# Three-round GNN kernel: half-block layer pipeline over shared PSUM banks, reordered adjacency blocks, first normalisation on the vector engine, last store on the sync queue

A Trainium2 kernel in raw Bass, reviewed for correctness before it was run.

## The reference

~~~python
import numpy as np
import jax
import jax.numpy as jnp
def _softmax(x, axis=-1):
    return jax.nn.softmax(x, axis=axis)
def _gelu(x):
    return jax.nn.gelu(x, approximate=True)
def _silu(x):
    return jax.nn.silu(x)
def _sigmoid(x):
    return jax.nn.sigmoid(x)
def _layernorm(x, axis=-1, eps=1e-05):
    m = jnp.mean(x, axis=axis, keepdims=True)
    v = jnp.var(x, axis=axis, keepdims=True)
    return (x - m) / jnp.sqrt(v + eps)
def _scatter_add(tgt, idx, src, axis=0):
    return tgt.at[idx].add(src)
def _segment_sum(src, seg, n):
    return jax.ops.segment_sum(src, seg, n)
kernel_name = 'mk_adj_preln_d1_adj_r2_6c22e1'
def setup_inputs(seed: int=0):
    np.random.seed(seed)
    _w = jnp.asarray
    def _rec_inputs():
        import jax
        import jax.numpy as jnp
        _gk = jax.random.key(seed)
        x = -0.000929 + 1 * jax.random.normal(jax.random.fold_in(_gk, 1), (4096, 128), jnp.float32)
        _a = jax.random.bernoulli(jax.random.fold_in(_gk, 2), 0.000488281, (4096, 4096))
        _a = jnp.logical_or(_a, jnp.swapaxes(_a, -1, -2))
        _a = jnp.logical_or(_a, jnp.eye(4096, dtype=bool))
        _af = _a.astype(jnp.float32)
        _af = _af * jax.random.uniform(jax.random.fold_in(_gk, 3), (4096, 4096), jnp.float32, 0.05, 1)
        adj = _af
        return (x, adj)
    x, adj = _rec_inputs()
    def _L0_gnn_setup():
        import jax, jax.numpy as jnp
        import numpy as np
        NEG_SLOPE = 0.01
        N_U, N_V = (4096, 4096)
        U_F, V_F = (128, 128)
        HIDS = [128, 128]
        NUM_ROUNDS = 3
        def _glorot(key, fan_in, fan_out):
            lim = np.sqrt(6.0 / (fan_in + fan_out)).astype(np.float32)
            return jax.random.uniform(key, (fan_in, fan_out), jnp.float32, -lim, lim)
        def _mlp(x, W1, b1, W2, b2, W3, b3):
            a = jax.nn.leaky_relu
            x = a(x @ W1 + b1, NEG_SLOPE)
            x = a(x @ W2 + b2, NEG_SLOPE)
            return a(x @ W3 + b3, NEG_SLOPE)
        key = jax.random.key(seed)
        ks = jax.random.split(key, 12)
        inp = {'u_node_feats': jax.random.normal(ks[0], (N_U, U_F), jnp.float32), 'v_node_feats': jax.random.normal(ks[1], (N_V, V_F), jnp.float32), 'uv_adj_mat': jax.random.uniform(ks[2], (N_V, N_U), jnp.float32), 'vu_adj_mat': jax.random.uniform(ks[3], (N_U, N_V), jnp.float32)}
        dims_uv = [U_F] + HIDS + [V_F]
        dims_vu = [V_F] + HIDS + [U_F]
        k = 4
        for tag, dims in (('uv', dims_uv), ('vu', dims_vu)):
            for i in range(3):
                inp[f'{tag}_W{i + 1}'] = _glorot(ks[k], dims[i], dims[i + 1])
                k += 1
                inp[f'{tag}_b{i + 1}'] = jnp.zeros((dims[i + 1],), jnp.float32)
        return inp
    _L0_gnn_all = _L0_gnn_setup()
    _L0_gnn_in = {k: v for k, v in _L0_gnn_all.items() if k in ('v_node_feats', 'uv_W1', 'uv_b1', 'uv_W2', 'uv_b2', 'uv_W3', 'uv_b3', 'vu_W1', 'vu_b1', 'vu_W2', 'vu_b2', 'vu_W3', 'vu_b3')}
    del _L0_gnn_all
    return {'x': x, 'adj': adj, 'L0_gnn_v_node_feats': _L0_gnn_in['v_node_feats'], 'L0_gnn_uv_W1': _L0_gnn_in['uv_W1'], 'L0_gnn_uv_b1': _L0_gnn_in['uv_b1'], 'L0_gnn_uv_W2': _L0_gnn_in['uv_W2'], 'L0_gnn_uv_b2': _L0_gnn_in['uv_b2'], 'L0_gnn_uv_W3': _L0_gnn_in['uv_W3'], 'L0_gnn_uv_b3': _L0_gnn_in['uv_b3'], 'L0_gnn_vu_W1': _L0_gnn_in['vu_W1'], 'L0_gnn_vu_b1': _L0_gnn_in['vu_b1'], 'L0_gnn_vu_W2': _L0_gnn_in['vu_W2'], 'L0_gnn_vu_b2': _L0_gnn_in['vu_b2'], 'L0_gnn_vu_W3': _L0_gnn_in['vu_W3'], 'L0_gnn_vu_b3': _L0_gnn_in['vu_b3']}
def reference(x, adj, L0_gnn_v_node_feats, L0_gnn_uv_W1, L0_gnn_uv_b1, L0_gnn_uv_W2, L0_gnn_uv_b2, L0_gnn_uv_W3, L0_gnn_uv_b3, L0_gnn_vu_W1, L0_gnn_vu_b1, L0_gnn_vu_W2, L0_gnn_vu_b2, L0_gnn_vu_W3, L0_gnn_vu_b3):
    import jax
    import jax.numpy as jnp
    def _L0_gnn_ref(u_node_feats, v_node_feats, uv_adj_mat, vu_adj_mat, uv_W1, uv_b1, uv_W2, uv_b2, uv_W3, uv_b3, vu_W1, vu_b1, vu_W2, vu_b2, vu_W3, vu_b3):
        import jax, jax.numpy as jnp
        import numpy as np
        NEG_SLOPE = 0.01
        N_U, N_V = (4096, 4096)
        U_F, V_F = (128, 128)
        HIDS = [128, 128]
        NUM_ROUNDS = 3
        def _glorot(key, fan_in, fan_out):
            lim = np.sqrt(6.0 / (fan_in + fan_out)).astype(np.float32)
            return jax.random.uniform(key, (fan_in, fan_out), jnp.float32, -lim, lim)
        def _mlp(x, W1, b1, W2, b2, W3, b3):
            a = jax.nn.leaky_relu
            x = a(x @ W1 + b1, NEG_SLOPE)
            x = a(x @ W2 + b2, NEG_SLOPE)
            return a(x @ W3 + b3, NEG_SLOPE)
        u, v = (u_node_feats, v_node_feats)
        for _ in range(NUM_ROUNDS):
            v = _mlp(uv_adj_mat @ u, uv_W1, uv_b1, uv_W2, uv_b2, uv_W3, uv_b3)
            u = _mlp(vu_adj_mat @ v, vu_W1, vu_b1, vu_W2, vu_b2, vu_W3, vu_b3)
        return v
    h = jnp.maximum(_layernorm(x, axis=-1), 0.0)
    x = x + _L0_gnn_ref(h, L0_gnn_v_node_feats, adj, adj, L0_gnn_uv_W1, L0_gnn_uv_b1, L0_gnn_uv_W2, L0_gnn_uv_b2, L0_gnn_uv_W3, L0_gnn_uv_b3, L0_gnn_vu_W1, L0_gnn_vu_b1, L0_gnn_vu_W2, L0_gnn_vu_b2, L0_gnn_vu_W3, L0_gnn_vu_b3)
    return x
_drawn_inputs = setup_inputs
def setup_inputs(seed=0):
    import zlib
    import numpy as np
    out = dict(_drawn_inputs(seed))
    spreads = {'L0_gnn_uv_b1': (0.0, 0.294),
     'L0_gnn_uv_b2': (0.0, 0.1),
     'L0_gnn_uv_b3': (0.0, 0.1),
     'L0_gnn_vu_b1': (0.0, 0.1),
     'L0_gnn_vu_b2': (0.0, 0.1),
     'L0_gnn_vu_b3': (0.0, 0.1)}
    factors = {}
    for name, (base, spread) in spreads.items():
        noise = np.random.default_rng([zlib.crc32(name.encode()), seed]).standard_normal(out[name].shape)
        drawn = base * np.exp(spread * noise) if base else spread * noise
        out[name] = jnp.asarray(drawn.astype(out[name].dtype))
    for name, factor in factors.items():
        out[name] = (out[name] * factor).astype(out[name].dtype)
    return out
~~~

## The kernel before

This version passed the check below.

~~~python
import concourse.bass as bass
from concourse import mybir
from contextlib import ExitStack
F32 = mybir.dt.float32
F32R = mybir.dt.float32r
ALU = mybir.AluOpType
ACT = mybir.ActivationFunctionType
P = 128
KT = 4
B = KT * P
RAW = 4
SPLIT = 5
LAG = 2
AHEAD = 2
TUNE = (1.3, 3.0, 5.0, 0.5)
SLOPE = 0.01
EPS = 1e-5
LAST = 5
def sweep_blocks(NB):
    def first_sweep(i):
        upper = [(i, j, 1, None) for j in range(i + 1, NB)]
        lower = [(i, j, 1, 2) for j in range(i)]
        row = []
        while upper or lower:
            if upper:
                row.append(upper.pop(0))
            if lower and (len(lower) > 1 or not upper):
                row.append(lower.pop(0))
        return row + [(i, i, 1, 2)]
    blocks = [(i, j, 1, None) for j in range(2, NB) for i in (0, 1)]
    blocks += [(0, 1, 1, None), (1, 1, 1, 2), (0, 0, 1, 2), (1, 0, 1, 2)]
    for i in range(2, NB):
        blocks += first_sweep(i)
    for p in (2, 4):
        up = [(i, j, p, p + 1) for i in range(NB - 2, -1, -1) for j in range(NB - 1, i, -1)]
        down = [(i, j, p + 1, p + 2 if p + 2 <= LAST else None) for i in range(NB) for j in range(i + 1)]
        up.insert(0, up.pop(2))
        down.insert(0, down.pop(2))
        blocks += up + down
    return blocks
def plan(blocks, NB):
    PRODUCT, LAYER, TO_LAYER1, TO_NEXT, TO_Y = 2.6, 0.9, TUNE[0], TUNE[1], TUNE[2]
    LOAD, SPLIT_TIME, EARLY = 2.92, 2.6, TUNE[3]
    need, rows, seen = {}, {}, {}
    for t, (i, j, p, q) in enumerate(blocks):
        for kind, r in (("lead", p), ("trail", q)):
            if r:
                need[(r, i)] = need.get((r, i), 0) + 1
                rows[(kind, r, i)] = rows.get((kind, r, i), 0) + 1
    known = {(0, j): 4.0 + 4.0 * ((j - 2) % NB) for j in range(NB)}
    order, jobs, waiting, splits = [], [], [], {}
    slot, ready, loaded = {}, {}, []
    groups, open_groups = {}, {"lead": [], "trail": []}
    bank_free = {"lead": [(0, None), (1, None)], "trail": [(0, None), (1, None)]}
    todo = {("lead", t) for t in range(len(blocks))} | {("trail", t) for t in range(len(blocks)) if blocks[t][3]}
    done = set()
    layer_done = [0, 0, 0]
    now = 0.0
    arriving = []
    def take_slot(k, at):
        t = len(slot)
        if t == len(blocks):
            return
        start = max(loaded[-1] if loaded else 2.0, ready[t - RAW] + 2.0 if t >= RAW else 0.0)
        loaded.append(start + LOAD)
        ready[t] = max(loaded[-1], at, ready[t - 1] if t else 0.0) + SPLIT_TIME
        slot[t] = k
        arriving.append((max(at, loaded[t]), t))
    def put_splits():
        while arriving and (arriving[0][0] <= now + EARLY or ready[arriving[0][1]] <= now + 0.1):
            splits.setdefault(len(order) - 1, []).append(arriving.pop(0)[1])
    def key_of(kind, t):
        i, _, p, q = blocks[t]
        return (kind, p if kind == "lead" else q, i)
    def when(kind, t):
        key = key_of(kind, t)
        y = (key[1] - 1, blocks[t][1])
        if t not in slot or ready[t] > now or y not in known or (kind == "trail" and ("lead", t) not in done):
            return None
        if key not in groups and not bank_free[kind]:
            return None
        if need[key[1:]] == 1 and len(jobs) > layer_done[0]:
            return None
        return max(known[y], ready[t])
    def product(kind, t):
        nonlocal now
        key = key_of(kind, t)
        if key not in groups:
            groups[key] = bank_free[kind].pop(0)
        put_splits()
        todo.discard((kind, t))
        done.add((kind, t))
        order.append((kind, t))
        now += PRODUCT
        rows[key] -= 1
        need[key[1:]] -= 1
        if rows[key] == 0:
            bank_free[kind].append((groups[key][0], key))
            if need[key[1:]] == 0:
                jobs.append((key[1], key[2], kind, t))
                waiting.append([now + TO_LAYER1, 1, len(jobs) - 1])
        if kind == "trail" or not blocks[t][3]:
            take_slot(slot[t], now)
    for k in range(SPLIT):
        take_slot(k, 0.0)
    while todo or waiting:
        able = [w for w in waiting if w[1] == 3 or layer_done[w[1]] >= w[2]]
        able = [w for w in able if layer_done[w[1] - 1] == w[2]]
        due = [w for w in able if w[0] <= now]
        if due:
            w = min(due, key=lambda w: w[2])
            waiting.remove(w)
            put_splits()
            now += LAYER
            order.append((f"layer{w[1]}", w[2]))
            layer_done[w[1] - 1] += 1
            if w[1] < 3:
                waiting.append([now + TO_NEXT, w[1] + 1, w[2]])
            else:
                known[jobs[w[2]][:2]] = now + TO_Y
            continue
        leads = [("lead", t) for t in range(len(blocks)) if ("lead", t) in todo and t in slot]
        trails = [("trail", t) for t in range(len(blocks)) if ("trail", t) in todo and ("lead", t) in done]
        times = {e: when(*e) for e in leads + trails}
        go_lead = [e for e in leads if times[e] is not None and times[e] <= now]
        go_trail = [e for e in trails if times[e] is not None and times[e] <= now]
        if go_trail and (not go_lead or len(trails) > LAG):
            product(*go_trail[0])
        elif go_lead:
            product(*go_lead[0])
        else:
            later = [t for t in list(times.values()) + [w[0] for w in able] if t is not None]
            now = max(now + 0.05, min([t for t in later if t > now] + [now + 0.2]))
    plan.time = now
    return order, jobs, splits, slot, groups
def build(nc, x, adj_blocks, weights, biases, out):
    NB = adj_blocks.shape[0]
    N = NB * B
    blocks = sweep_blocks(NB)
    order, jobs, splits, slot, groups = plan(blocks, NB)
    job_of = {(p, i): m for m, (p, i, _, _) in enumerate(jobs)}
    product_no, last_use = {}, {}
    for kind, a in order:
        if kind in ("lead", "trail"):
            product_no[(kind, a)] = len(product_no) + 1
            last_use[a] = product_no[(kind, a)]
    before_in_slot, holder = {}, {}
    for t in range(len(blocks)):
        before_in_slot[t] = holder.get(slot[t])
        holder[slot[t]] = t
    def row_of(kind, t):
        return (kind, blocks[t][2 if kind == "lead" else 3], blocks[t][0])
    first, last = {}, {}
    for e in product_no:
        first.setdefault(row_of(*e), e)
        last[row_of(*e)] = e
    job_end = {(kind, t): m for m, (_, _, kind, t) in enumerate(jobs)}
    saves = [e for e in product_no if last[row_of(*e)] == e and e not in job_end]
    assert all(kind == "trail" for kind, _ in saves)
    save_no = {e: n + 1 for n, e in enumerate(saves)}
    saved_as = {row_of(*e)[1:]: n for e, n in save_no.items()}
    with ExitStack() as ctx:
        def sbuf(name, shape, dt=F32):
            return ctx.enter_context(nc.sbuf_tensor(name, shape, dt))
        def psum(name):
            return ctx.enter_context(nc.psum_tensor(name, [P, B], F32))
        def sem(name):
            return ctx.enter_context(nc.semaphore(name))
        raw = [sbuf(f"raw{k}", [P, KT * B]) for k in range(RAW)]
        a_hi = [sbuf(f"a_hi{k}", [P, KT * B], F32R) for k in range(SPLIT)]
        a_lo = [sbuf(f"a_lo{k}", [P, KT * B], F32R) for k in range(SPLIT)]
        y_hi = [sbuf(f"y_hi{g}", [P, N], F32R) for g in range(2)]
        y_lo = [sbuf(f"y_lo{g}", [P, N], F32R) for g in range(2)]
        partial = [sbuf(f"partial{i}", [P, B]) for i in range(NB)]
        x0 = sbuf("x0", [P, B])
        h1 = sbuf("h1", [P, B])
        h2 = sbuf("h2", [P, B])
        yv = sbuf("yv", [P, B])
        w_sb = [[sbuf(f"w{s}{n}", [P, P]) for n in range(3)] for s in range(2)]
        b_sb = [[sbuf(f"b{s}{n}", [P, 1]) for n in range(2)] for s in range(2)]
        b3_sb = [sbuf(f"b3_{s}", [P, P]) for s in range(2)]
        stats = sbuf("stats", [P, KT, 6])
        moments = sbuf("moments", [P, NB * KT, 2])
        std = sbuf("std", [P, NB * KT])
        rstd = sbuf("rstd", [P, NB * KT])
        shift = sbuf("shift", [P, NB * KT])
        bank = {"lead": [psum(f"lead{k}") for k in range(2)],
                "trail": [psum(f"trail{k}") for k in range(2)]}
        ps1, ps2, ps3 = psum("ps1"), psum("ps2"), psum("ps3")
        weights_landed = sem("weights_landed")
        x_landed = [sem(f"x_landed{j}") for j in range(NB)]
        raw_landed = [sem(f"raw_landed{k}") for k in range(RAW)]
        hi_ready = sem("hi_ready")
        lo_ready = sem("lo_ready")
        products = sem("products")
        saved = sem("saved")
        x0_ready = sem("x0_ready")
        layer_done = [sem(f"layer{n + 1}_done") for n in range(3)]
        bias1_done = sem("bias1_done")
        bias2_done = sem("bias2_done")
        h1_ready = sem("h1_ready")
        h2_ready = sem("h2_ready")
        bias3_done = sem("bias3_done")
        relu3_done = sem("relu3_done")
        y_hi_ready = sem("y_hi_ready")
        y_ready = sem("y_ready")
        norm_step = sem("norm_step")
        var_ready = sem("var_ready")
        std_ready = sem("std_ready")
        rstd_ready = sem("rstd_ready")
        scaled = sem("scaled")
        relu_ready = sem("relu_ready")
        y0_hi_ready = sem("y0_hi_ready")
        h_ready = sem("h_ready")
        x_again = [sem(f"x_again{i}") for i in range(NB)]
        out_written = sem("out_written")
        block = ctx.enter_context(nc.Block())
        h_order = []
        for _, j, _, _ in blocks:
            if j not in h_order:
                h_order.append(j)
        assert [b[1] for b in blocks[0:2 * NB:2]] == h_order
        def x_rows(i):
            return x[i * B:(i + 1) * B, :].rearrange("(k p) f -> p k f", p=P)
        def tiles(buf):
            return buf[:, :].rearrange("p (k f) -> p k f", f=P)
        def final(m):
            return jobs[m][0] == LAST
        def y_at(m):
            p, i = jobs[m][:2]
            return (y_hi[p % 2][:, i * B:(i + 1) * B], y_lo[p % 2][:, i * B:(i + 1) * B])
        def splits_before(m):
            return sum(not final(k) for k in range(m))
        def pieces_now(n, pieces):
            if n + 1 == len(order) or order[n + 1][0] in ("lead", "trail"):
                return len(pieces)
            return AHEAD
        @block.sync
        def _(sp):
            def load_weights():
                for s in range(2):
                    for n in range(3):
                        sp.dma_start(w_sb[s][n][:, :], weights[s][n]).then_inc(weights_landed, 16)
                    for n in range(2):
                        sp.dma_start(b_sb[s][n][:, :], biases[s][n].rearrange("(p a) -> p a", a=1))\
                            .then_inc(weights_landed, 16)
                    sp.dma_start(b3_sb[s][:, :], biases[s][2].partition_broadcast(P))\
                        .then_inc(weights_landed, 16)
            for t, (i, j, _, _) in enumerate(blocks):
                if t < NB:
                    sp.dma_start(tiles(partial[h_order[t]]), x_rows(h_order[t])).then_inc(x_landed[h_order[t]], 16)
                if t >= RAW:
                    sp.wait_ge(lo_ready, KT * (t - RAW + 1))
                sp.dma_start(raw[t % RAW][:, :], adj_blocks[i, j, :, :]).then_inc(raw_landed[t % RAW], 16)
                if t == NB:
                    load_weights()
        @block.gpsimd
        def _(pool):
            for n, j in enumerate(h_order):
                pool.wait_ge(rstd_ready, n + 1)
                if n:
                    pool.wait_ge(h_ready, n)
                for k in range(KT):
                    c = n * KT + k
                    ins = pool.tensor_scalar(yv[:, k * P:(k + 1) * P], partial[j][:, k * P:(k + 1) * P],
                                             rstd[:, c:c + 1], shift[:, c:c + 1], ALU.mult, ALU.add)
                ins.then_inc(scaled, 1)
                pool.wait_ge(scaled, n + 1)
                pool.tensor_scalar(yv[:, :], yv[:, :], 0.0, None, ALU.max).then_inc(relu_ready, 1)
                pool.wait_ge(y0_hi_ready, n + 1)
                at = slice(j * B, (j + 1) * B)
                pool.tensor_tensor(y_lo[0][:, at], yv[:, :], y_hi[0][:, at].bitcast(F32), ALU.subtract)\
                    .then_inc(h_ready, 1)
            ends = [m for m in range(len(jobs)) if final(m)]
            def store(m):
                i = jobs[m][1]
                pool.wait_ge(y_ready, m + 1)
                pool.dma_start(out[i * B:(i + 1) * B, :].rearrange("(k p) f -> p k f", p=P),
                               tiles(partial[i])).then_inc(out_written, 16)
            for n, m in enumerate(ends):
                i = jobs[m][1]
                pool.wait_ge(x0_ready, m + 1)
                pool.dma_start(tiles(partial[i]), x_rows(i)).then_inc(x_again[i], 16)
                if n:
                    store(ends[n - 1])
            store(ends[-1])
            pool.wait_ge(out_written, 16 * len(ends))
        @block.scalar
        def _(act):
            def root(n):
                act.wait_ge(var_ready, n + 1)
                at = slice(n * KT, (n + 1) * KT)
                act.activation(std[:, at], std[:, at], ACT.Sqrt).then_inc(std_ready, 1)
            def y0_hi(n):
                j = h_order[n]
                act.wait_ge(relu_ready, n + 1)
                act.activation(y_hi[0][:, j * B:(j + 1) * B], yv[:, :], ACT.Copy).then_inc(y0_hi_ready, 1)
            def split_hi(t, k):
                if t == 0 and k == 0:
                    root(0)
                    root(1)
                    y0_hi(0)
                if k == 0:
                    if before_in_slot[t] is not None:
                        act.wait_ge(products, last_use[before_in_slot[t]])
                    act.wait_ge(raw_landed[t % RAW], 16 * (t // RAW + 1))
                at = slice(k * B, (k + 1) * B)
                act.activation(a_hi[slot[t]][:, at], raw[t % RAW][:, at], ACT.Copy).then_inc(hi_ready, 1)
                n = t // 2
                if t % 2 == 0 and k == 3 and n + 2 < NB:
                    root(n + 2)
                if t % 2 == 1 and k == 1 and n + 1 < NB:
                    y0_hi(n + 1)
            for t in splits[-1]:
                for k in range(KT):
                    split_hi(t, k)
            tail = []
            for n, (kind, a) in enumerate(order):
                m, s = a, 1 - jobs[a][0] % 2 if kind[:5] == "layer" else None
                if kind == "layer1":
                    if m == 0:
                        act.wait_ge(weights_landed, 16 * 12)
                    act.wait_ge(layer_done[0], m + 1)
                    if m >= 1:
                        act.wait_ge(layer_done[1], m)
                    act.activation(h1[:, :], ps1[:, :], ACT.Identity, bias=b_sb[s][0][:, 0:1]).then_inc(bias1_done, 1)
                elif kind == "layer2":
                    act.wait_ge(layer_done[1], m + 1)
                    if m >= 1:
                        act.wait_ge(layer_done[2], m)
                    act.activation(h2[:, :], ps2[:, :], ACT.Identity, bias=b_sb[s][1][:, 0:1]).then_inc(bias2_done, 1)
                elif kind == "layer3" and not final(m):
                    act.wait_ge(relu3_done, m + 1)
                    act.activation(y_at(m)[0], yv[:, :], ACT.Copy).then_inc(y_hi_ready, 1)
                tail += [(t, k) for t in splits.get(n, []) for k in range(KT)]
                now = pieces_now(n, tail)
                for piece in tail[:now]:
                    split_hi(*piece)
                tail = tail[now:]
        @block.vector
        def _(dve):
            step = [0]
            def own(ins):
                step[0] += 1
                ins.then_inc(norm_step, 1)
                dve.wait_ge(norm_step, step[0])
            def leaky_relu(h):
                return dve.scalar_tensor_tensor(out=h[:, :], in0=h[:, :], scalar=SLOPE, in1=h[:, :],
                                                op0=ALU.mult, op1=ALU.max)
            def variance(n):
                j = h_order[n]
                dve.wait_ge(x_landed[j], 16)
                for k in range(KT):
                    ins = dve.bn_stats(stats[:, k, :], partial[j][:, k * P:(k + 1) * P])
                own(ins)
                for k in range(KT):
                    ins = dve.bn_aggr(moments[:, n * KT + k, :], stats[:, k, :])
                own(ins)
                at = slice(n * KT, (n + 1) * KT)
                dve.tensor_scalar(std[:, at], moments[:, at, 1], EPS, None, ALU.add).then_inc(var_ready, 1)
            def scale(n):
                at = slice(n * KT, (n + 1) * KT)
                dve.wait_ge(std_ready, n + 1)
                own(dve.reciprocal(rstd[:, at], std[:, at]))
                dve.scalar_tensor_tensor(out=shift[:, at], in0=moments[:, at, 0], scalar=-1.0,
                                         in1=rstd[:, at], op0=ALU.mult, op1=ALU.mult).then_inc(rstd_ready, 1)
            def split_lo(t, k):
                if t == 0 and k == 0:
                    for n in range(2):
                        variance(n)
                        scale(n)
                dve.wait_ge(hi_ready, KT * t + k + 1)
                at = slice(k * B, (k + 1) * B)
                dve.tensor_tensor(a_lo[slot[t]][:, at], raw[t % RAW][:, at],
                                  a_hi[slot[t]][:, at].bitcast(F32), ALU.subtract).then_inc(lo_ready, 1)
                n = t // 2
                if t % 2 == 0 and k == 1 and n + 2 < NB:
                    variance(n + 2)
                if t % 2 == 1 and k == 1 and n + 2 < NB:
                    scale(n + 2)
            for t in splits[-1]:
                for k in range(KT):
                    split_lo(t, k)
            tail = []
            for n, (kind, a) in enumerate(order):
                if kind in ("lead", "trail"):
                    t, e = a, (kind, a)
                    src = bank[kind][groups[row_of(kind, t)][0]]
                    if e in job_end:
                        m = job_end[e]
                        p, i = jobs[m][:2]
                        dve.wait_ge(products, product_no[e])
                        if m >= 1:
                            dve.wait_ge(layer_done[0], m)
                        if (p, i) in saved_as:
                            dve.wait_ge(saved, saved_as[(p, i)])
                            ins = dve.tensor_tensor(x0[:, :], src[:, :], partial[i][:, :], ALU.add)
                        else:
                            ins = dve.tensor_copy(x0[:, :], src[:, :])
                        ins.then_inc(x0_ready, 1)
                    elif e in save_no:
                        i = blocks[t][0]
                        dve.wait_ge(products, product_no[e])
                        dve.tensor_copy(partial[i][:, :], src[:, :]).then_inc(saved, 1)
                elif kind in ("layer1", "layer2"):
                    m = a
                    h, biased, ready = (h1, bias1_done, h1_ready) if kind == "layer1" else (h2, bias2_done, h2_ready)
                    dve.wait_ge(biased, m + 1)
                    leaky_relu(h).then_inc(ready, 1)
                elif kind == "layer3":
                    m = a
                    p, i = jobs[m][:2]
                    if m == 0:
                        dve.wait_ge(weights_landed, 16 * 12)
                    dve.wait_ge(layer_done[2], m + 1)
                    if m >= 1:
                        dve.wait_ge(y_ready, m)
                    dve.tensor_tensor(tiles(yv), tiles(ps3),
                                      b3_sb[1 - p % 2][:, :].unsqueeze(1).to_broadcast([P, KT, P]),
                                      ALU.add).then_inc(bias3_done, 1)
                    dve.wait_ge(bias3_done, m + 1)
                    leaky_relu(yv).then_inc(relu3_done, 1)
                    if final(m):
                        dve.wait_ge(relu3_done, m + 1)
                        dve.wait_ge(x_again[i], 16)
                        dve.tensor_tensor(partial[i][:, :], partial[i][:, :], yv[:, :], ALU.add)\
                            .then_inc(y_ready, 1)
                    else:
                        hi, lo = y_at(m)
                        dve.wait_ge(y_hi_ready, splits_before(m) + 1)
                        dve.tensor_tensor(lo, yv[:, :], hi.bitcast(F32), ALU.subtract).then_inc(y_ready, 1)
                tail += [(t, k) for t in splits.get(n, []) for k in range(KT)]
                now = pieces_now(n, tail)
                for piece in tail[:now]:
                    split_lo(*piece)
                tail = tail[now:]
        @block.tensor
        def _(pe):
            for kind, a in order:
                if kind in ("lead", "trail"):
                    t, e = a, (kind, a)
                    i, j, p, q = blocks[t]
                    r = p if kind == "lead" else q
                    row = row_of(kind, t)
                    dst = bank[kind][groups[row][0]][:, :]
                    if r == 1:
                        pe.wait_ge(h_ready, h_order.index(j) + 1)
                    else:
                        pe.wait_ge(y_ready, job_of[(r - 1, j)] + 1)
                    if first[row] == e and groups[row][1]:
                        before = last[groups[row][1]]
                        if before in job_end:
                            pe.wait_ge(x0_ready, job_end[before] + 1)
                        else:
                            pe.wait_ge(saved, save_no[before])
                    for k in range(KT):
                        yk = slice((j * KT + k) * P, (j * KT + k + 1) * P)
                        ak = slice(k * B, (k + 1) * B)
                        yh, yl = y_hi[(r - 1) % 2][:, yk], y_lo[(r - 1) % 2][:, yk]
                        ah, al = a_hi[slot[t]][:, ak], a_lo[slot[t]][:, ak]
                        if kind == "lead":
                            pe.wait_ge(lo_ready, KT * t + k + 1)
                        pe.matmul(dst, yh, ah, start=(first[row] == e and k == 0), stop=False)
                        pe.matmul(dst, yh, al, start=False, stop=False)
                        ins = pe.matmul(dst, yl, ah, start=False, stop=(last[row] == e and k == KT - 1))
                    ins.then_inc(products, 1)
                    continue
                m, s = a, 1 - jobs[a][0] % 2
                w = w_sb[s][int(kind[-1]) - 1][:, :]
                if kind == "layer1":
                    if m == 0:
                        pe.wait_ge(weights_landed, 16 * 12)
                    pe.wait_ge(x0_ready, m + 1)
                    if m >= 1:
                        pe.wait_ge(h1_ready, m)
                    pe.matmul(ps1[:, :], w, x0[:, :], start=True, stop=True).then_inc(layer_done[0], 1)
                elif kind == "layer2":
                    pe.wait_ge(h1_ready, m + 1)
                    if m >= 1:
                        pe.wait_ge(h2_ready, m)
                    pe.matmul(ps2[:, :], w, h1[:, :], start=True, stop=True).then_inc(layer_done[1], 1)
                else:
                    pe.wait_ge(h2_ready, m + 1)
                    if m >= 1:
                        pe.wait_ge(bias3_done, m)
                    for k in range(KT):
                        ins = pe.matmul(ps3[:, k * P:(k + 1) * P], h2[:, k * P:(k + 1) * P], w,
                                        start=True, stop=True)
                    ins.then_inc(layer_done[2], 1)
def kernel(x, adj, L0_gnn_v_node_feats, L0_gnn_uv_W1, L0_gnn_uv_b1, L0_gnn_uv_W2, L0_gnn_uv_b2,
           L0_gnn_uv_W3, L0_gnn_uv_b3, L0_gnn_vu_W1, L0_gnn_vu_b1, L0_gnn_vu_W2, L0_gnn_vu_b2,
           L0_gnn_vu_W3, L0_gnn_vu_b3):
    import numpy as np
    import concourse.bacc as bacc
    from concourse.bass_utils import run_bass_kernel_spmd
    x = np.asarray(x)
    nb = x.shape[0] // B
    blocks = np.ascontiguousarray(np.asarray(adj).reshape(nb, B, nb, KT, P).transpose(0, 2, 4, 3, 1)
                                  .reshape(nb, nb, P, KT * B))
    arrays = {"x": x, "adj_blocks": blocks}
    for side, ws in (("uv", (L0_gnn_uv_W1, L0_gnn_uv_W2, L0_gnn_uv_W3)),
                     ("vu", (L0_gnn_vu_W1, L0_gnn_vu_W2, L0_gnn_vu_W3))):
        for n, w in enumerate(ws):
            arrays[f"{side}_w{n + 1}"] = np.asarray(w)
    for side, bs in (("uv", (L0_gnn_uv_b1, L0_gnn_uv_b2, L0_gnn_uv_b3)),
                     ("vu", (L0_gnn_vu_b1, L0_gnn_vu_b2, L0_gnn_vu_b3))):
        for n, b in enumerate(bs):
            arrays[f"{side}_b{n + 1}"] = np.asarray(b)
    nc = bacc.Bacc("TRN2", target_bir_lowering=False, num_devices=1)
    ap = {name: nc.dram_tensor(name, a.shape, mybir.dt.from_np(a.dtype), kind="ExternalInput").ap()
          for name, a in arrays.items()}
    out = nc.dram_tensor("out", x.shape, mybir.dt.from_np(x.dtype), kind="ExternalOutput").ap()
    build(nc, ap["x"], ap["adj_blocks"],
          [[ap[f"{side}_w{n + 1}"] for n in range(3)] for side in ("uv", "vu")],
          [[ap[f"{side}_b{n + 1}"] for n in range(3)] for side in ("uv", "vu")], out)
    return run_bass_kernel_spmd(nc, [arrays], core_ids=[0]).results[0]["out"]
~~~

## The change

The change shortens the latency from a finished adjacency row to a usable `y` block. The three MLP layers run in two 256-column halves, and each half passes through its own PSUM bank in a pair that alternates between layer events. The sweeps take more blocks early, so that the tensor engine has work while it waits for a `y` block. At the start, the vector engine normalises the first `x` block and later statistics are spread among the first adjacency splits; at the end, the sync queue stores the last output block.

~~~diff
--- before.py
+++ after.py
@@ -9,9 +9,13 @@
 KT = 4
 B = KT * P
 RAW = 4
 SPLIT = 5
-LAG = 2
+UP = [(2, 0), (5, 1), (5, 2)]
+DOWN = [(2, 0), (5, 0)]
+LAG = 3
+PARTS = 2
+W = B // PARTS
 AHEAD = 2
 TUNE = (1.3, 3.0, 5.0, 0.5)
 SLOPE = 0.01
 EPS = 1e-5
@@ -33,10 +37,12 @@
         blocks += first_sweep(i)
     for p in (2, 4):
         up = [(i, j, p, p + 1) for i in range(NB - 2, -1, -1) for j in range(NB - 1, i, -1)]
         down = [(i, j, p + 1, p + 2 if p + 2 <= LAST else None) for i in range(NB) for j in range(i + 1)]
-        up.insert(0, up.pop(2))
-        down.insert(0, down.pop(2))
+        for a, b in UP:
+            up.insert(b, up.pop(a))
+        for a, b in DOWN:
+            down.insert(b, down.pop(a))
         blocks += up + down
     return blocks
 def plan(blocks, NB):
     PRODUCT, LAYER, TO_LAYER1, TO_NEXT, TO_Y = 2.6, 0.9, TUNE[0], TUNE[1], TUNE[2]
@@ -185,9 +191,9 @@
         rstd = sbuf("rstd", [P, NB * KT])
         shift = sbuf("shift", [P, NB * KT])
         bank = {"lead": [psum(f"lead{k}") for k in range(2)],
                 "trail": [psum(f"trail{k}") for k in range(2)]}
-        ps1, ps2, ps3 = psum("ps1"), psum("ps2"), psum("ps3")
+        layer_bank = [[psum(f"layer{k}_{n}") for n in range(PARTS)] for k in range(2)]
         weights_landed = sem("weights_landed")
         x_landed = [sem(f"x_landed{j}") for j in range(NB)]
         raw_landed = [sem(f"raw_landed{k}") for k in range(RAW)]
         hi_ready = sem("hi_ready")
@@ -213,20 +219,32 @@
         y0_hi_ready = sem("y0_hi_ready")
         h_ready = sem("h_ready")
         x_again = [sem(f"x_again{i}") for i in range(NB)]
         out_written = sem("out_written")
+        last_written = sem("last_written")
         block = ctx.enter_context(nc.Block())
         h_order = []
         for _, j, _, _ in blocks:
             if j not in h_order:
                 h_order.append(j)
         assert [b[1] for b in blocks[0:2 * NB:2]] == h_order
         def x_rows(i):
             return x[i * B:(i + 1) * B, :].rearrange("(k p) f -> p k f", p=P)
-        def tiles(buf):
-            return buf[:, :].rearrange("p (k f) -> p k f", f=P)
+        def tiles(buf, at=slice(0, B)):
+            return buf[:, at].rearrange("p (k f) -> p k f", f=P)
+        parts = [(n + 1, slice(n * W, (n + 1) * W)) for n in range(PARTS)]
+        layer_events = [(int(kind[-1]), a) for kind, a in order if kind[:5] == "layer"]
+        turn = {e: n for n, e in enumerate(layer_events)}
+        def layer_out(layer, m, n):
+            return layer_bank[turn[(layer, m)] % 2][n][:, 0:W]
         def final(m):
             return jobs[m][0] == LAST
+        ends = [m for m in range(len(jobs)) if final(m)]
+        def store(queue, m):
+            i = jobs[m][1]
+            queue.wait_ge(y_ready, PARTS * (m + 1))
+            return queue.dma_start(out[i * B:(i + 1) * B, :].rearrange("(k p) f -> p k f", p=P),
+                                   tiles(partial[i]))
         def y_at(m):
             p, i = jobs[m][:2]
             return (y_hi[p % 2][:, i * B:(i + 1) * B], y_lo[p % 2][:, i * B:(i + 1) * B])
         def splits_before(m):
@@ -253,39 +271,33 @@
                     sp.wait_ge(lo_ready, KT * (t - RAW + 1))
                 sp.dma_start(raw[t % RAW][:, :], adj_blocks[i, j, :, :]).then_inc(raw_landed[t % RAW], 16)
                 if t == NB:
                     load_weights()
+            store(sp, ends[-1]).then_inc(last_written, 16)
+            sp.wait_ge(last_written, 16)
         @block.gpsimd
         def _(pool):
-            for n, j in enumerate(h_order):
+            for n, j in enumerate(h_order[1:], 1):
                 pool.wait_ge(rstd_ready, n + 1)
-                if n:
-                    pool.wait_ge(h_ready, n)
+                pool.wait_ge(h_ready, n)
                 for k in range(KT):
                     c = n * KT + k
                     ins = pool.tensor_scalar(yv[:, k * P:(k + 1) * P], partial[j][:, k * P:(k + 1) * P],
                                              rstd[:, c:c + 1], shift[:, c:c + 1], ALU.mult, ALU.add)
                 ins.then_inc(scaled, 1)
-                pool.wait_ge(scaled, n + 1)
+                pool.wait_ge(scaled, n)
                 pool.tensor_scalar(yv[:, :], yv[:, :], 0.0, None, ALU.max).then_inc(relu_ready, 1)
                 pool.wait_ge(y0_hi_ready, n + 1)
                 at = slice(j * B, (j + 1) * B)
                 pool.tensor_tensor(y_lo[0][:, at], yv[:, :], y_hi[0][:, at].bitcast(F32), ALU.subtract)\
                     .then_inc(h_ready, 1)
-            ends = [m for m in range(len(jobs)) if final(m)]
-            def store(m):
-                i = jobs[m][1]
-                pool.wait_ge(y_ready, m + 1)
-                pool.dma_start(out[i * B:(i + 1) * B, :].rearrange("(k p) f -> p k f", p=P),
-                               tiles(partial[i])).then_inc(out_written, 16)
             for n, m in enumerate(ends):
                 i = jobs[m][1]
-                pool.wait_ge(x0_ready, m + 1)
+                pool.wait_ge(x0_ready, PARTS * (m + 1))
                 pool.dma_start(tiles(partial[i]), x_rows(i)).then_inc(x_again[i], 16)
                 if n:
-                    store(ends[n - 1])
-            store(ends[-1])
-            pool.wait_ge(out_written, 16 * len(ends))
+                    store(pool, ends[n - 1]).then_inc(out_written, 16)
+            pool.wait_ge(out_written, 16 * (len(ends) - 1))
         @block.scalar
         def _(act):
             def root(n):
                 act.wait_ge(var_ready, n + 1)
@@ -293,22 +305,25 @@
                 act.activation(std[:, at], std[:, at], ACT.Sqrt).then_inc(std_ready, 1)
             def y0_hi(n):
                 j = h_order[n]
                 act.wait_ge(relu_ready, n + 1)
-                act.activation(y_hi[0][:, j * B:(j + 1) * B], yv[:, :], ACT.Copy).then_inc(y0_hi_ready, 1)
+                act.activation(y_hi[0][:, j * B:(j + 1) * B], yv[:, :], ACT.Relu).then_inc(y0_hi_ready, 1)
             def split_hi(t, k):
                 if t == 0 and k == 0:
                     root(0)
-                    root(1)
                     y0_hi(0)
                 if k == 0:
                     if before_in_slot[t] is not None:
                         act.wait_ge(products, last_use[before_in_slot[t]])
                     act.wait_ge(raw_landed[t % RAW], 16 * (t // RAW + 1))
                 at = slice(k * B, (k + 1) * B)
                 act.activation(a_hi[slot[t]][:, at], raw[t % RAW][:, at], ACT.Copy).then_inc(hi_ready, 1)
                 n = t // 2
-                if t % 2 == 0 and k == 3 and n + 2 < NB:
+                if (t, k) == (0, 2):
+                    root(1)
+                if (t, k) == (1, 3):
+                    root(2)
+                if t % 2 == 0 and t and k == 3 and n + 2 < NB:
                     root(n + 2)
                 if t % 2 == 1 and k == 1 and n + 1 < NB:
                     y0_hi(n + 1)
             for t in splits[-1]:
@@ -319,20 +334,25 @@
                 m, s = a, 1 - jobs[a][0] % 2 if kind[:5] == "layer" else None
                 if kind == "layer1":
                     if m == 0:
                         act.wait_ge(weights_landed, 16 * 12)
-                    act.wait_ge(layer_done[0], m + 1)
                     if m >= 1:
-                        act.wait_ge(layer_done[1], m)
-                    act.activation(h1[:, :], ps1[:, :], ACT.Identity, bias=b_sb[s][0][:, 0:1]).then_inc(bias1_done, 1)
+                        act.wait_ge(layer_done[1], PARTS * m)
+                    for n1, at in parts:
+                        act.wait_ge(layer_done[0], PARTS * m + n1)
+                        act.activation(h1[:, at], layer_out(1, m, n1 - 1), ACT.Identity, bias=b_sb[s][0][:, 0:1])\
+                            .then_inc(bias1_done, 1)
                 elif kind == "layer2":
-                    act.wait_ge(layer_done[1], m + 1)
                     if m >= 1:
-                        act.wait_ge(layer_done[2], m)
-                    act.activation(h2[:, :], ps2[:, :], ACT.Identity, bias=b_sb[s][1][:, 0:1]).then_inc(bias2_done, 1)
+                        act.wait_ge(layer_done[2], PARTS * m)
+                    for n1, at in parts:
+                        act.wait_ge(layer_done[1], PARTS * m + n1)
+                        act.activation(h2[:, at], layer_out(2, m, n1 - 1), ACT.Identity, bias=b_sb[s][1][:, 0:1])\
+                            .then_inc(bias2_done, 1)
                 elif kind == "layer3" and not final(m):
-                    act.wait_ge(relu3_done, m + 1)
-                    act.activation(y_at(m)[0], yv[:, :], ACT.Copy).then_inc(y_hi_ready, 1)
+                    for n1, at in parts:
+                        act.wait_ge(relu3_done, PARTS * m + n1)
+                        act.activation(y_at(m)[0][:, at], yv[:, at], ACT.Copy).then_inc(y_hi_ready, 1)
                 tail += [(t, k) for t in splits.get(n, []) for k in range(KT)]
                 now = pieces_now(n, tail)
                 for piece in tail[:now]:
                     split_hi(*piece)
@@ -343,10 +363,10 @@
             def own(ins):
                 step[0] += 1
                 ins.then_inc(norm_step, 1)
                 dve.wait_ge(norm_step, step[0])
-            def leaky_relu(h):
-                return dve.scalar_tensor_tensor(out=h[:, :], in0=h[:, :], scalar=SLOPE, in1=h[:, :],
+            def leaky_relu(h, at):
+                return dve.scalar_tensor_tensor(out=h[:, at], in0=h[:, at], scalar=SLOPE, in1=h[:, at],
                                                 op0=ALU.mult, op1=ALU.max)
             def variance(n):
                 j = h_order[n]
                 dve.wait_ge(x_landed[j], 16)
@@ -363,21 +383,42 @@
                 dve.wait_ge(std_ready, n + 1)
                 own(dve.reciprocal(rstd[:, at], std[:, at]))
                 dve.scalar_tensor_tensor(out=shift[:, at], in0=moments[:, at, 0], scalar=-1.0,
                                          in1=rstd[:, at], op0=ALU.mult, op1=ALU.mult).then_inc(rstd_ready, 1)
+            def first_y0():
+                j = h_order[0]
+                dve.wait_ge(rstd_ready, 1)
+                for k in range(KT):
+                    at = slice(k * P, (k + 1) * P)
+                    ins = dve.tensor_scalar(yv[:, at], partial[j][:, at], rstd[:, k:k + 1], shift[:, k:k + 1],
+                                            ALU.mult, ALU.add)
+                ins.then_inc(relu_ready, 1)
+                dve.wait_ge(y0_hi_ready, 1)
+                at = slice(j * B, (j + 1) * B)
+                dve.scalar_tensor_tensor(out=y_lo[0][:, at], in0=yv[:, :], scalar=0.0,
+                                         in1=y_hi[0][:, at].bitcast(F32), op0=ALU.max, op1=ALU.subtract)\
+                    .then_inc(h_ready, 1)
             def split_lo(t, k):
                 if t == 0 and k == 0:
-                    for n in range(2):
-                        variance(n)
-                        scale(n)
+                    variance(0)
+                    scale(0)
+                    first_y0()
                 dve.wait_ge(hi_ready, KT * t + k + 1)
                 at = slice(k * B, (k + 1) * B)
                 dve.tensor_tensor(a_lo[slot[t]][:, at], raw[t % RAW][:, at],
                                   a_hi[slot[t]][:, at].bitcast(F32), ALU.subtract).then_inc(lo_ready, 1)
                 n = t // 2
-                if t % 2 == 0 and k == 1 and n + 2 < NB:
+                if (t, k) == (0, 0):
+                    variance(1)
+                if (t, k) == (0, 3):
+                    scale(1)
+                if (t, k) == (1, 1):
+                    variance(2)
+                if (t, k) == (2, 0):
+                    scale(2)
+                if t % 2 == 0 and t and k == 1 and n + 2 < NB:
                     variance(n + 2)
-                if t % 2 == 1 and k == 1 and n + 2 < NB:
+                if t % 2 == 1 and t > 1 and k == 1 and n + 2 < NB:
                     scale(n + 2)
             for t in splits[-1]:
                 for k in range(KT):
                     split_lo(t, k)
@@ -390,46 +431,56 @@
                         m = job_end[e]
                         p, i = jobs[m][:2]
                         dve.wait_ge(products, product_no[e])
                         if m >= 1:
-                            dve.wait_ge(layer_done[0], m)
+                            dve.wait_ge(layer_done[0], PARTS * m)
                         if (p, i) in saved_as:
                             dve.wait_ge(saved, saved_as[(p, i)])
-                            ins = dve.tensor_tensor(x0[:, :], src[:, :], partial[i][:, :], ALU.add)
-                        else:
-                            ins = dve.tensor_copy(x0[:, :], src[:, :])
-                        ins.then_inc(x0_ready, 1)
+                        for _, at in parts:
+                            if (p, i) in saved_as:
+                                ins = dve.tensor_tensor(x0[:, at], src[:, at], partial[i][:, at], ALU.add)
+                            else:
+                                ins = dve.tensor_copy(x0[:, at], src[:, at])
+                            ins.then_inc(x0_ready, 1)
                     elif e in save_no:
                         i = blocks[t][0]
                         dve.wait_ge(products, product_no[e])
                         dve.tensor_copy(partial[i][:, :], src[:, :]).then_inc(saved, 1)
                 elif kind in ("layer1", "layer2"):
                     m = a
-                    h, biased, ready = (h1, bias1_done, h1_ready) if kind == "layer1" else (h2, bias2_done, h2_ready)
-                    dve.wait_ge(biased, m + 1)
-                    leaky_relu(h).then_inc(ready, 1)
+                    h, biased, ready = ((h1, bias1_done, h1_ready) if kind == "layer1"
+                                        else (h2, bias2_done, h2_ready))
+                    for n1, at in parts:
+                        dve.wait_ge(biased, PARTS * m + n1)
+                        leaky_relu(h, at).then_inc(ready, 1)
                 elif kind == "layer3":
                     m = a
                     p, i = jobs[m][:2]
                     if m == 0:
                         dve.wait_ge(weights_landed, 16 * 12)
-                    dve.wait_ge(layer_done[2], m + 1)
                     if m >= 1:
-                        dve.wait_ge(y_ready, m)
-                    dve.tensor_tensor(tiles(yv), tiles(ps3),
-                                      b3_sb[1 - p % 2][:, :].unsqueeze(1).to_broadcast([P, KT, P]),
-                                      ALU.add).then_inc(bias3_done, 1)
-                    dve.wait_ge(bias3_done, m + 1)
-                    leaky_relu(yv).then_inc(relu3_done, 1)
+                        dve.wait_ge(y_ready, PARTS * m)
+                    for n1, at in parts:
+                        dve.wait_ge(layer_done[2], PARTS * m + n1)
+                        dve.tensor_tensor(tiles(yv, at),
+                                          layer_out(3, m, n1 - 1).rearrange("p (k f) -> p k f", f=P),
+                                          b3_sb[1 - p % 2][:, :].unsqueeze(1).to_broadcast([P, W // P, P]),
+                                          ALU.add).then_inc(bias3_done, 1)
+                    for n1, at in parts:
+                        dve.wait_ge(bias3_done, PARTS * m + n1)
+                        leaky_relu(yv, at).then_inc(relu3_done, 1)
                     if final(m):
-                        dve.wait_ge(relu3_done, m + 1)
                         dve.wait_ge(x_again[i], 16)
-                        dve.tensor_tensor(partial[i][:, :], partial[i][:, :], yv[:, :], ALU.add)\
-                            .then_inc(y_ready, 1)
+                        for n1, at in parts:
+                            dve.wait_ge(relu3_done, PARTS * m + n1)
+                            dve.tensor_tensor(partial[i][:, at], partial[i][:, at], yv[:, at], ALU.add)\
+                                .then_inc(y_ready, 1)
                     else:
                         hi, lo = y_at(m)
-                        dve.wait_ge(y_hi_ready, splits_before(m) + 1)
-                        dve.tensor_tensor(lo, yv[:, :], hi.bitcast(F32), ALU.subtract).then_inc(y_ready, 1)
+                        for n1, at in parts:
+                            dve.wait_ge(y_hi_ready, PARTS * splits_before(m) + n1)
+                            dve.tensor_tensor(lo[:, at], yv[:, at], hi[:, at].bitcast(F32), ALU.subtract)\
+                                .then_inc(y_ready, 1)
                 tail += [(t, k) for t in splits.get(n, []) for k in range(KT)]
                 now = pieces_now(n, tail)
                 for piece in tail[:now]:
                     split_lo(*piece)
@@ -444,50 +495,50 @@
                     row = row_of(kind, t)
                     dst = bank[kind][groups[row][0]][:, :]
                     if r == 1:
                         pe.wait_ge(h_ready, h_order.index(j) + 1)
-                    else:
-                        pe.wait_ge(y_ready, job_of[(r - 1, j)] + 1)
                     if first[row] == e and groups[row][1]:
                         before = last[groups[row][1]]
                         if before in job_end:
-                            pe.wait_ge(x0_ready, job_end[before] + 1)
+                            pe.wait_ge(x0_ready, PARTS * (job_end[before] + 1))
                         else:
                             pe.wait_ge(saved, save_no[before])
                     for k in range(KT):
                         yk = slice((j * KT + k) * P, (j * KT + k + 1) * P)
                         ak = slice(k * B, (k + 1) * B)
                         yh, yl = y_hi[(r - 1) % 2][:, yk], y_lo[(r - 1) % 2][:, yk]
                         ah, al = a_hi[slot[t]][:, ak], a_lo[slot[t]][:, ak]
+                        if r > 1 and k % (W // P) == 0:
+                            pe.wait_ge(y_ready, PARTS * job_of[(r - 1, j)] + k // (W // P) + 1)
                         if kind == "lead":
                             pe.wait_ge(lo_ready, KT * t + k + 1)
                         pe.matmul(dst, yh, ah, start=(first[row] == e and k == 0), stop=False)
                         pe.matmul(dst, yh, al, start=False, stop=False)
                         ins = pe.matmul(dst, yl, ah, start=False, stop=(last[row] == e and k == KT - 1))
                     ins.then_inc(products, 1)
                     continue
                 m, s = a, 1 - jobs[a][0] % 2
-                w = w_sb[s][int(kind[-1]) - 1][:, :]
-                if kind == "layer1":
-                    if m == 0:
-                        pe.wait_ge(weights_landed, 16 * 12)
-                    pe.wait_ge(x0_ready, m + 1)
-                    if m >= 1:
-                        pe.wait_ge(h1_ready, m)
-                    pe.matmul(ps1[:, :], w, x0[:, :], start=True, stop=True).then_inc(layer_done[0], 1)
-                elif kind == "layer2":
-                    pe.wait_ge(h1_ready, m + 1)
-                    if m >= 1:
-                        pe.wait_ge(h2_ready, m)
-                    pe.matmul(ps2[:, :], w, h1[:, :], start=True, stop=True).then_inc(layer_done[1], 1)
-                else:
-                    pe.wait_ge(h2_ready, m + 1)
-                    if m >= 1:
-                        pe.wait_ge(bias3_done, m)
-                    for k in range(KT):
-                        ins = pe.matmul(ps3[:, k * P:(k + 1) * P], h2[:, k * P:(k + 1) * P], w,
-                                        start=True, stop=True)
-                    ins.then_inc(layer_done[2], 1)
+                layer = int(kind[-1])
+                w = w_sb[s][layer - 1][:, :]
+                if m == 0 and layer == 1:
+                    pe.wait_ge(weights_landed, 16 * 12)
+                if turn[(layer, m)] >= 2:
+                    before, b = layer_events[turn[(layer, m)] - 2]
+                    pe.wait_ge((bias1_done, bias2_done, bias3_done)[before - 1], PARTS * (b + 1))
+                for n1, at in parts:
+                    dst = layer_out(layer, m, n1 - 1)
+                    if layer == 1:
+                        pe.wait_ge(x0_ready, PARTS * m + n1)
+                        ins = pe.matmul(dst, w, x0[:, at], start=True, stop=True)
+                    elif layer == 2:
+                        pe.wait_ge(h1_ready, PARTS * m + n1)
+                        ins = pe.matmul(dst, w, h1[:, at], start=True, stop=True)
+                    else:
+                        pe.wait_ge(h2_ready, PARTS * m + n1)
+                        for k in range(0, W, P):
+                            ins = pe.matmul(dst[:, k:k + P], h2[:, at.start + k:at.start + k + P], w,
+                                            start=True, stop=True)
+                    ins.then_inc(layer_done[layer - 1], 1)
 def kernel(x, adj, L0_gnn_v_node_feats, L0_gnn_uv_W1, L0_gnn_uv_b1, L0_gnn_uv_W2, L0_gnn_uv_b2,
            L0_gnn_uv_W3, L0_gnn_uv_b3, L0_gnn_vu_W1, L0_gnn_vu_b1, L0_gnn_vu_W2, L0_gnn_vu_b2,
            L0_gnn_vu_W3, L0_gnn_vu_b3):
     import numpy as np
~~~

## The check

The check is the build for the chip, then a run in the instruction-level simulator with its race detector on. The run must end, and the outputs must be finite and agree with the reference within bounds. The ways it can end:

A. it passes
B. a data race: two accesses to the same memory (SBUF, PSUM or DRAM) that nothing orders, a PSUM bank conflict among them
C. a semaphore race: a wait that different increments can meet, or an increment or clear that is not ordered with a wait and can change what the wait sees
D. deadlock or hang: instructions wait on each other for ever, whether the build finds the cycle, the simulator stops, or the run times out
E. NaN or inf turns up in an output or on the way
F. wrong values: finite, but they differ from the reference by more than the check allows
G. a read of memory that was never written or still holds another tile's data, or an access out of bounds
H. the build refuses the kernel: no space, an operand or instruction that the hardware rules do not allow, or a check of the builder such as low-precision accumulation
I. the chip stops the program with an error

## The review, before the run

**Layer PSUM banks.** This is the largest structural change. `layer_bank` holds four full-bank tensors, and with two lead and two trail banks that makes exactly 8. Event number `turn` writes pair `turn % 2`. Before writing, PE waits for the evacuation of event `turn - 2` with `PARTS * (b + 1)` on `bias1_done`, `bias2_done` or `bias3_done`. ACT (layers 1 and 2) and DVE (layer 3) raise these once per half, after the PSUM read. The two halves lie in different banks, so PE may write half 1 while half 0 is read. Layer 3 issues two `start=True` matmuls in one bank on disjoint columns. The Trainium skill's PSUM page says such a start clears bits, not data, so the first result survives.

**Half counts.** Each of `x0_ready`, `layer_done`, `bias*_done`, `h*_ready`, `relu3_done` and `y_ready` rises by 2 per job. For job 3, half 1 waits for 7 and half 2 for 8. `y_hi_ready` skips final jobs, and its wait uses `splits_before(m)` to match.

**Reuse of x0, h1, h2 and yv.**
- `x0` waits for `layer_done[0] >= PARTS * m`.
- `h1` waits for `layer_done[1] >= PARTS * m`.
- `h2` waits for `layer_done[2] >= PARTS * m`.
- `yv` waits for `y_ready >= PARTS * m`.

Each covers both halves of the previous job. The plan already puts layer2(m-1) before layer1(m) and layer3(m-1) before layer2(m), so these waits form no cycle with PE order.

**Products on half a y block.** At k=0 PE waits for `PARTS * job + 1`, and at k=2 for `PARTS * job + 2`. Half 0 is columns 0–255 of the block, which are k=0 and k=1. Overwriting `y_hi[p % 2]` in job (p+2, i) needs every y of round p+1, hence every product that read the old block.

**First normalisation.** `relu_ready` and `h_ready` now have two incrementing engines. DVE gives increment 1 of each; Pool's first iteration waits for `h_ready >= 1`, which follows ACT's `relu_ready >= 1` through `y0_hi_ready`. The increments are therefore totally ordered. `scaled` starts at n=1 and waits for n, which matches. For block 0, `Relu` gives hi, and `max(yv, 0) - hi` gives lo. Later blocks are already clamped, so `Relu` acts as a copy.

**Start-up order.**
- `root(1)` after piece (0,2) needs `variance(1)`, after (0,0).
- `scale(1)` after (0,3) needs `root(1)`.
- `y0_hi(1)` after (1,1) needs `scale(1)` and Pool.
- `root(2)` after (1,3) needs `variance(2)`, after (1,1).
- `scale(2)` after (2,0) needs `root(2)`.

From t=2 the old cadence resumes, with no n missed or repeated.

**Block order.** This deserves the least trust, because the plan must still terminate. `up` begins (5,6), (4,5), (4,6), (6,7), (5,7), (4,7). Rows 5 and 4 hold both lead banks, so (6,7) waits. The trail of (7,7) needs no lead bank and frees a slot for (5,7), which ends row 5 and gives (6,7) its bank. The trail of (6,7) then frees a slot for (4,7).

`down` begins (2,2), (1,1), (0,0), (1,0), (2,0). Here (0,0) waits for a bank, (1,0) ends row 1 and supplies it, and in the first `down` the trail of (1,1) later admits (2,1). Five slots suffice. In both sweeps the earlier trail groups finish during the wait for y, so `assert all(kind == "trail" ...)` holds.

**Output.** Pool stores seven blocks and waits for 16·7; SP stores the eighth on its own semaphore. Reloading `x` into `partial[i]` waits for `x0_ready` of both halves, and the final add waits for `x_again[i]`.

**Shapes and space.** Layer-3 views are [P, 2, 128] on all operands. SBUF tensors are unchanged, at about 204 KiB per partition. DVE reads at most one PSUM input per instruction. The hi/lo arithmetic is unchanged.

Chances: A 0.88, B 0.03, C 0.015, D 0.035, E 0.005, F 0.015, G 0.005, H 0.01, I 0.005.

Forecast: A

## The result

The version passed the check.

## An earlier try

An earlier version of this change failed with a semaphore race:

~~~text
SemaphoreRace: SP (I-453) increments semaphore 145:out_written from 112 to 128 and is not ordered after Pool (I-10960)'s wait for it >= 112, which can be met by Pool (I-556) (incremented it to 112) and also by this update: on hardware the wait may pass after either.
~~~

From that version to this one:

~~~diff
--- before.py
+++ after.py
@@ -220,6 +220,7 @@
         h_ready = sem("h_ready")
         x_again = [sem(f"x_again{i}") for i in range(NB)]
         out_written = sem("out_written")
+        last_written = sem("last_written")
         block = ctx.enter_context(nc.Block())
         h_order = []
         for _, j, _, _ in blocks:
@@ -241,8 +242,8 @@
         def store(queue, m):
             i = jobs[m][1]
             queue.wait_ge(y_ready, PARTS * (m + 1))
-            queue.dma_start(out[i * B:(i + 1) * B, :].rearrange("(k p) f -> p k f", p=P),
-                            tiles(partial[i])).then_inc(out_written, 16)
+            return queue.dma_start(out[i * B:(i + 1) * B, :].rearrange("(k p) f -> p k f", p=P),
+                                   tiles(partial[i]))
         def y_at(m):
             p, i = jobs[m][:2]
             return (y_hi[p % 2][:, i * B:(i + 1) * B], y_lo[p % 2][:, i * B:(i + 1) * B])
@@ -271,8 +272,8 @@
                 sp.dma_start(raw[t % RAW][:, :], adj_blocks[i, j, :, :]).then_inc(raw_landed[t % RAW], 16)
                 if t == NB:
                     load_weights()
-            store(sp, ends[-1])
-            sp.wait_ge(out_written, 16 * len(ends))
+            store(sp, ends[-1]).then_inc(last_written, 16)
+            sp.wait_ge(last_written, 16)
         @block.gpsimd
         def _(pool):
             for n, j in enumerate(h_order[1:], 1):
@@ -294,7 +295,7 @@
                 pool.wait_ge(x0_ready, PARTS * (m + 1))
                 pool.dma_start(tiles(partial[i]), x_rows(i)).then_inc(x_again[i], 16)
                 if n:
-                    store(pool, ends[n - 1])
+                    store(pool, ends[n - 1]).then_inc(out_written, 16)
             pool.wait_ge(out_written, 16 * (len(ends) - 1))
         @block.scalar
         def _(act):
~~~

## Why

**Output stores.** The earlier try decides this one. Pool and SP both raised `out_written`, while Pool waited for 16·7 = 112. Six Pool stores plus SP's store also make 112, and nothing ordered SP's completion after Pool's wait. The tool named exactly this: SP moves the count "from 112 to 128" and is "not ordered after Pool (I-10960)'s wait".

SP's own wait in that try was for 16·8 = 128, which only all eight stores can meet. Pool's wait was the ambiguous one. Now `store(sp, ends[-1]).then_inc(last_written, 16)` has its own semaphore. Pool's seven increments alone reach `16 * (len(ends) - 1)`, and SP now waits for its own store on `last_written`; the printed difference between the two versions serves this separation alone.

**Semaphores that still have two writers.** DVE and Pool both raise `relu_ready` and `h_ready`, yet these pass, because their increments form a chain. DVE's first `relu_ready` leads through ACT's `y0_hi_ready` to DVE's first `h_ready`, and Pool, whose loop begins at n=1, meets `pool.wait_ge(h_ready, n)` before its first write. That wait also keeps Pool from overwriting `yv` while DVE still reads it. Pool's `pool.wait_ge(scaled, n)` follows from the loop starting at 1. Had it stayed at n + 1, Pool would wait for 2 after a single increment and hang (not run).

**Alternating PSUM pairs.** Eight banks are in use: two lead, two trail and two pairs for the layers. An event reuses the pair of the event two places earlier, and PE waits for that event's evacuation with `PARTS * (b + 1)`, which covers both halves. A count of `PARTS * b + 1` would not by itself keep PE from writing the second half while its bank was still being read, though other waits may cover many of the cases (not run).

**Half-block counts.** In job m, half `n1` waits for `PARTS * m + n1`, while reuse of a whole buffer waits for `PARTS * m`. `y_hi_ready` skips final jobs, so its wait uses `splits_before(m)`. For r > 1 the products wait for `y_ready` at k=0 and k=2, where `k // (W // P)` is 0 and 1, because each half holds two 128-column pieces.

**Reuse on one engine.** DVE waits for its own `bias3_done` before `leaky_relu(yv, at)`, and for `relu3_done` before the final add. The Trainium skill's VectorE page says in-order issue alone does not make a same-engine read after write safe, so these waits carry weight.

**Start-up interleave.** `variance(1)` follows piece (0,0), `root(1)` follows (0,2) and `scale(1)` follows (0,3). `y0_hi(1)` follows (1,1), by which point Pool can have run. The guards `t and` and `t > 1` stop the general rule from repeating n=2. Without them `variance(2)` would be issued twice and `var_ready` would run ahead (not run).

**Reordered blocks.** `plan` had to finish and the `assert` on `saves` had to hold before any simulation. The pass shows that both did, and that the engine order it produced drains.

The evidence does not show which waits are strictly needed, and no run left any of them out. It also says nothing about other values of `UP`, `DOWN`, `LAG` or `PARTS` in the new code.

## On a chip

A simulator pass leaves open the accuracy of the hi/lo products and of `ACT.Sqrt` on silicon; the skill's ScalarE page says the square-root table is built to a loose error budget and should be measured, while for the `float32r` rounding nothing is shown. It also leaves the speed gain open, since the order comes from the constants in `TUNE` and in `plan`, as the code shows.

## The review in hindsight

The forecast was right. The step that bears on the known failure is "Pool stores seven blocks and waits for 16·7; SP stores the eighth on its own semaphore." It found the arrangement that separates this version from the failing one.

It did not say why the separation matters. Noting that six Pool stores and one SP store also make 112 would have shown that a shared count is ambiguous for Pool's wait. The review applied that kind of reasoning to `relu_ready` and `h_ready`, where "The increments are therefore totally ordered" is the argument that closes the question.

One gap is real. For the assertion it says that "the earlier trail groups finish during the wait for y", without tracing the rows. The pass agrees with the conclusion, but that sentence was not worked out. The walk through the first blocks of `up` and `down` does match the lists the code builds.

## What to carry to other kernels

When work is moved from one engine to another, list every semaphore that gains a second incrementing engine, and ask whether each wait can be met by a different set of increments. Check whether the increments form one chain ordered by completion (issue order does not order the completions of DMAs), and whether the wait needs all of them; where neither holds, give the moved work its own semaphore. A wait that needs only some of the increments is the one to look for, even where another wait in the kernel covers the total.
